# Double-buffering the kept rows of layers 0 and 1, with their channel sum and pooling moved one block later

A Trainium2 kernel in raw Bass, reviewed for correctness before it was run.

## The reference

~~~python
import numpy as np
import jax
import jax.numpy as jnp
def _softmax(x, axis=-1):
    return jax.nn.softmax(x, axis=axis)
def _gelu(x):
    return jax.nn.gelu(x, approximate=True)
def _silu(x):
    return jax.nn.silu(x)
def _sigmoid(x):
    return jax.nn.sigmoid(x)
def _layernorm(x, axis=-1, eps=1e-05):
    m = jnp.mean(x, axis=axis, keepdims=True)
    v = jnp.var(x, axis=axis, keepdims=True)
    return (x - m) / jnp.sqrt(v + eps)
def _scatter_add(tgt, idx, src, axis=0):
    return tgt.at[idx].add(src)
def _segment_sum(src, seg, n):
    return jax.ops.segment_sum(src, seg, n)
kernel_name = 'mk_rec_standalone_d1_rec_r8_23d28b'
def setup_inputs(seed: int=0):
    np.random.seed(seed)
    _w = jnp.asarray
    def _rec_inputs():
        import jax
        import jax.numpy as jnp
        _rk = jax.random.key(seed)
        r_inputs = -0.000611745 + 1.00059 * jax.random.normal(jax.random.fold_in(_rk, 1), (2048, 39, 16), jnp.float32)
        return r_inputs
    r_inputs = _rec_inputs()
    def _L0_rec_setup():
        import jax, jax.numpy as jnp
        import numpy as np
        B, M, K = (512, 39, 16)
        CIN_LAYERS = [128, 128, 128]
        key = jax.random.key(seed)
        ks = jax.random.split(key, 8)
        inputs = jax.random.normal(ks[0], (B, M, K), jnp.float32)
        params = {}
        h = M
        for i, f in enumerate(CIN_LAYERS):
            params[f'W{i}'] = jax.random.normal(ks[1 + 2 * i], (h * M, f), jnp.float32) * 0.05
            params[f'b{i}'] = jnp.zeros((f,), jnp.float32)
            h = f // 2
        out_size = sum((f // 2 for f in CIN_LAYERS))
        params['W_lin'] = jax.random.normal(ks[7], (out_size, 1), jnp.float32) * 0.05
        return {'inputs': inputs, **params}
    _L0_rec_all = _L0_rec_setup()
    _L0_rec_in = {k: v for k, v in _L0_rec_all.items() if k in ('W0', 'b0', 'W1', 'b1', 'W2', 'b2', 'W_lin')}
    del _L0_rec_all
    return {'r_inputs': r_inputs, 'L0_rec_W0': _L0_rec_in['W0'], 'L0_rec_b0': _L0_rec_in['b0'], 'L0_rec_W1': _L0_rec_in['W1'], 'L0_rec_b1': _L0_rec_in['b1'], 'L0_rec_W2': _L0_rec_in['W2'], 'L0_rec_b2': _L0_rec_in['b2'], 'L0_rec_W_lin': _L0_rec_in['W_lin']}
def reference(r_inputs, L0_rec_W0, L0_rec_b0, L0_rec_W1, L0_rec_b1, L0_rec_W2, L0_rec_b2, L0_rec_W_lin):
    import jax
    import jax.numpy as jnp
    def _L0_rec_ref(inputs, W0, b0, W1, b1, W2, b2, W_lin):
        import jax, jax.numpy as jnp
        import numpy as np
        B, M, K = (512, 39, 16)
        CIN_LAYERS = [128, 128, 128]
        Ws = [W0, W1, W2]
        bs = [b0, b1, b2]
        x0 = inputs
        prev = inputs
        results = []
        for i, f in enumerate(CIN_LAYERS):
            h = prev.shape[1]
            Wr = Ws[i].reshape(h, M, f)
            z = jax.nn.relu(jnp.einsum('bhk,bmk,hmf->bfk', prev, x0, Wr) + bs[i][None, :, None])
            half = f // 2
            results.append(z[:, :half])
            prev = z[:, half:]
        pooled = jnp.sum(jnp.concatenate(results, axis=1), axis=-1)
        return pooled @ W_lin
    y = _L0_rec_ref(r_inputs, L0_rec_W0, L0_rec_b0, L0_rec_W1, L0_rec_b1, L0_rec_W2, L0_rec_b2, L0_rec_W_lin)
    return y
_drawn_inputs = setup_inputs
def setup_inputs(seed=0):
    import zlib
    import numpy as np
    out = dict(_drawn_inputs(seed))
    spreads = {'L0_rec_b0': (0.0, 0.1), 'L0_rec_b1': (0.0, 0.1), 'L0_rec_b2': (0.0, 0.458)}
    factors = {}
    for name, (base, spread) in spreads.items():
        noise = np.random.default_rng([zlib.crc32(name.encode()), seed]).standard_normal(out[name].shape)
        drawn = base * np.exp(spread * noise) if base else spread * noise
        out[name] = jnp.asarray(drawn.astype(out[name].dtype))
    for name, factor in factors.items():
        out[name] = (out[name] * factor).astype(out[name].dtype)
    return out
~~~

## The kernel before

This version passed the check below.

~~~python
from contextlib import ExitStack
import concourse.bass as bass
from concourse import mybir
F32 = mybir.dt.float32
ALU = mybir.AluOpType
ACT = mybir.ActivationFunctionType
P = 128
QUAD = 32
BANK = 512
def cin_kernel(nc, x, w0, w0_mirror, w1, w2, b0, b1, b2, w_lin, out, dims):
    BATCH, M, K, F = dims
    HALF = F // 2
    NBLK = x.shape[0]
    NB = x.shape[2]
    BB = NB // K
    D = (M + 1) // 2
    DPC = P // M
    C0 = (D - 2) // DPC
    IC = M - QUAD
    ROWS0 = [DPC * M + (IC if c < 2 else 0) for c in range(C0)]
    QPT = P // QUAD
    T = M // QPT
    T2, T1 = T, T + 1
    CHUNKS = [(0, t) for t in range(T)] + [(0, T2)] + [(1, t) for t in range(T)] + [(0, T1)]
    CH = len(CHUNKS)
    ORDER = [CH - 1] + list(range(CH - 1))
    RUNS = [(0, 1), (1, 1), (2, 2), (4, 2), (6, 2), (8, 2), (10, 1), (11, 1), (12, 2), (14, 2), (16, 2), (18, 2)]
    RUN_OF = [n for n, (_, w) in enumerate(RUNS) for _ in range(w)]
    NR = len(RUNS)
    X0_GROUPS = [(0, 1), (1, 2), (2, 4), (4, C0)]
    XB_GROUPS = [(0, 1), (1, 3), (3, 5), (5, T)]
    NH = NB // BANK
    RING = 10
    U = 2
    assert NH == 2 and 2 * CH % RING == 0 and NBLK % U == 0 and HALF == 2 * QUAD and M == QPT * T + 3
    assert D == DPC * C0 + 2 and DPC * M + IC <= P
    STEPS = NBLK // U
    ROT_LOADS = [DPC + 1, DPC + 1, DPC, DPC]
    BC_T1, BC_T2 = len(XB_GROUPS), len(XB_GROUPS) + 1
    BC_LOADS = [QPT] * len(XB_GROUPS) + [1, 2]
    SMALL = 7
    TAIL_RUNS, TAIL = 8, 12
    LAST = NBLK - 1
    assert BATCH == P // QUAD * BANK
    with ExitStack() as ctx:
        def sb(name, shape):
            return ctx.enter_context(nc.sbuf_tensor(name, shape, F32))
        def ps(name, shape):
            return ctx.enter_context(nc.psum_tensor(name, shape, F32))
        def sem(name):
            return ctx.enter_context(nc.semaphore(name))
        w0_sb = sb("w0_sb", [P, C0 + 1, F])
        w1_sb = sb("w1_sb", [P, CH, F])
        w2_sb = sb("w2_sb", [P, CH, HALF])
        bias = sb("bias", [P, 3])
        wl_col = sb("wl_col", [P, 2])
        ones = sb("ones", [P, QUAD])
        x_rep = sb("x_rep", [P, NB])
        x_rot = sb("x_rot", [P, C0, NB])
        x_seed = sb("x_seed", [P, NB])
        x_rep_s = sb("x_rep_s", [P, BANK])
        x_rot_s = sb("x_rot_s", [P, BANK])
        x_bc = sb("x_bc", [P, U, T + 2, NB])
        prev = [[sb(f"prev{l}{a}", [P, NB]) for a in range(2)] for l in (1, 2)]
        prod = sb("prod", [P, RING, NB])
        w0m_sb = prod[:, RING - 1, 0:(C0 + 1) * F].rearrange("p (c f) -> p c f", f=F)
        res01 = sb("res01", [P, NB])
        res2 = sb("res2", [P, BANK])
        sum01 = sb("sum01", [P, BB])
        sum2 = sb("sum2", [P, BB])
        pool01 = sb("pool01", [P, BATCH])
        pool2 = sb("pool2", [P, BB + BATCH])
        y_sb = x_seed[:, 0:BANK]
        acc0 = ps("acc0", [P, NH, BANK])
        acc1 = ps("acc1", [P, NH, BANK])
        acc2 = ps("acc2", [P, BANK])
        acc_y = ps("acc_y", [P, BANK])
        w0_loaded = sem("w0_loaded")
        w0_cleared = sem("w0_cleared")
        w0_ready = sem("w0_ready")
        w1_loaded = sem("w1_loaded")
        w2_loaded = sem("w2_loaded")
        w2_ready = sem("w2_ready")
        small_loaded = sem("small_loaded")
        ones_ready = sem("ones_ready")
        split_loaded = sem("split_loaded")
        pairs_asked = sem("pairs_asked")
        rep_loaded = sem("rep_loaded")
        seed_cleared = sem("seed_cleared")
        seed_loaded = sem("seed_loaded")
        seed_spread = sem("seed_spread")
        rot_loaded = [sem(f"rot_loaded{g}") for g in range(len(X0_GROUPS))]
        bc_loaded = [[sem(f"bc_loaded{u}{g}") for g in range(len(XB_GROUPS) + 2)]
                     for u in range(U)]
        prod0_ready = sem("prod0_ready")
        prod_ready = sem("prod_ready")
        chunk_used = sem("chunk_used")
        split_used = sem("split_used")
        acc0_full = sem("acc0_full")
        prev_ready = [sem(f"prev{l}_ready") for l in (1, 2)]
        res01_ready = sem("res01_ready")
        res2_ready = sem("res2_ready")
        res2_cleared = sem("res2_cleared")
        sum01_ready = sem("sum01_ready")
        sum2_ready = sem("sum2_ready")
        pooled = sem("pooled")
        y_ready = sem("y_ready")
        y_copied = sem("y_copied")
        y_stored = sem("y_stored")
        block = ctx.enter_context(nc.Block())
        @block.sync
        def _(sp):
            def rows_of(i, first, ap, col=0):
                base = x[i, first:first + 1, col:NB]
                return bass.AP(tensor=base.tensor, offset=base.offset, ap=ap)
            def load_split(i):
                for h in range(NH):
                    rows = slice(HALF * h, HALF * h + HALF)
                    src = rows_of(i, IC, [[NB, QUAD], [0, 2], [1, BANK]], BANK * h)
                    sp.dma_start(x_rep_s[rows, :], src).then_inc(split_loaded, 16)
                    src = rows_of(i, IC + D - 2, [[NB, QUAD], [NB, 2], [1, BANK]], BANK * h)
                    sp.dma_start(x_rot_s[rows, :], src).then_inc(split_loaded, 16)
            def load_pairs(i):
                for r, n in ((0, 48), (48, 48), (96, ROWS0[0] - 96)):
                    sp.dma_start(x_rep[r:r + n, :], x[i, r % M:r % M + n, :]).then_inc(rep_loaded, 16)
                for g, (c0, c1) in enumerate(X0_GROUPS):
                    for d in range(DPC):
                        src = rows_of(i, DPC * c0 + d, [[NB, M], [DPC * NB, c1 - c0], [1, NB]])
                        sp.dma_start(x_rot[M * d:M * d + M, c0:c1, :], src).then_inc(rot_loaded[g], 16)
                    if g < 2:
                        src = x[i, D - 2 + g:D - 2 + g + IC, :]
                        sp.dma_start(x_rot[DPC * M:DPC * M + IC, g, :], src).then_inc(rot_loaded[g], 16)
            def load_bc(i, u):
                for g, (t0, t1) in enumerate(XB_GROUPS):
                    for q in range(QPT):
                        src = rows_of(i, QPT * t0 + q, [[0, QUAD], [QPT * NB, t1 - t0], [1, NB]])
                        sp.dma_start(x_bc[QUAD * q:QUAD * q + QUAD, u, t0:t1, :], src).then_inc(bc_loaded[u][g], 16)
                for q in range(2):
                    src = rows_of(i, QPT * T + q, [[0, HALF], [1, NB]])
                    sp.dma_start(x_bc[HALF * q:HALF * q + HALF, u, T2, :], src).then_inc(bc_loaded[u][BC_T2], 16)
                src = rows_of(i, M - 1, [[0, P], [1, NB]])
                sp.dma_start(x_bc[:, u, T1, :], src).then_inc(bc_loaded[u][BC_T1], 16)
            load_split(0)
            load_pairs(0)
            sp.dma_start(w1_sb[:], w1).then_inc(w1_loaded, 16)
            sp.dma_start(w2_sb[:], w2).then_inc(w2_loaded, 16)
            sp.wait_ge(split_used, 1)
            load_split(1)
            sp.wait_ge(acc0_full, 1)
            load_pairs(1)
            load_bc(1, 1)
            sp.wait_ge(split_used, 2)
            load_split(2)
            sp.wait_ge(acc0_full, 2)
            load_pairs(2)
            sp.wait_ge(prod_ready, 2 * NR)
            load_bc(2, 0)
            sp.wait_ge(split_used, 3)
            load_split(3)
            sp.wait_ge(acc0_full, 3)
            load_pairs(3)
            sp.wait_ge(prod_ready, 4 * NR)
            load_bc(3, 1)
            with sp.Fori(1, STEPS - 1) as j:
                for u in range(U):
                    i = j * U + u
                    sp.wait_ge(split_used, i + 2)
                    load_split(i + 2)
                    sp.wait_ge(acc0_full, i + 2)
                    sp.sem_inc(pairs_asked, 1)
                    load_pairs(i + 2)
                    sp.wait_ge(prod_ready, i * (2 * NR) + 2 * NR)
                    load_bc(i + 2, u)
            sp.wait_ge(y_copied, 1)
            y_rows = x_seed[0:P - QUAD + 1:QUAD, 0:BANK]
            sp.dma_start(out, y_rows).then_inc(y_stored, 16)
            sp.wait_ge(y_stored, 16)
        @block.vector
        def _(dve):
            def seed(t):
                rows = ((0, HALF, T), (HALF, P, T + 1)) if t == T2 else ((0, P, T + 2 if t == T1 else t),)
                for r0, r1, row in rows:
                    nc.vector.stream_shuffle(x_bc[r0:r1, 0, t, :], x_seed[r0:r1, :],
                                             [row] * QUAD).then_inc(seed_spread, 1)
            def product_split(i):
                dve.wait_ge(split_loaded, i * (32 * NH) + 32 * NH)
                nc.vector.tensor_tensor(x_rot_s[:], x_rot_s[:], x_rep_s[:], ALU.mult).then_inc(prod0_ready, 1)
            def products0(i, seeds=()):
                dve.wait_ge(rep_loaded, i * (16 * 3) + 16 * 3)
                for g, (c0, c1) in enumerate(X0_GROUPS):
                    dve.wait_ge(rot_loaded[g], i * (16 * ROT_LOADS[g]) + 16 * ROT_LOADS[g])
                    for c in range(c0, c1):
                        r = x_rot[0:ROWS0[c], c, :]
                        nc.vector.tensor_tensor(r, r, x_rep[0:ROWS0[c], :], ALU.mult).then_inc(prod0_ready, 1)
                        if c < len(seeds):
                            seed(seeds[c])
            def product(layer, n, u, phase=0):
                pos, w = RUNS[n]
                a, t = CHUNKS[ORDER[pos]]
                s = (phase + pos) % RING
                old, new = prev[layer - 1][a], x_bc[:, u, t, :]
                if w == 2:
                    twice = old[:].rearrange("p (o n) -> p o n", o=1).to_broadcast([P, w, NB])
                    mul = nc.vector.tensor_tensor(prod[:, s:s + w, :], twice, x_bc[:, u, t:t + w, :], ALU.mult)
                elif layer == 1 and t == T1:
                    for h in range(NH):
                        k, cols = slice(HALF * h, HALF * h + HALF), slice(BANK * h, BANK * h + BANK)
                        mul = nc.vector.tensor_tensor(prod[k, s, cols], old[k, cols], new[k, cols], ALU.mult)
                else:
                    mul = nc.vector.tensor_tensor(prod[:, s, :], old[:], new, ALU.mult)
                mul.then_inc(prod_ready, 1)
            def products1_seeded():
                spread = {0: 1, 1: 2, 2: 4, 3: 6, 4: 8, 5: 10, 6: 12}
                late = {2: (6,), 3: (7, 8), 4: (T2,)}
                for n, (pos, w) in enumerate(RUNS):
                    if n in spread:
                        dve.wait_ge(seed_spread, spread[n])
                    if pos in (0, 11):
                        dve.wait_ge(prev_ready[0], 1 if pos == 0 else 2)
                    dve.wait_ge(chunk_used, pos + w)
                    product(1, n, 0)
                    for t in late.get(n, ()):
                        seed(t)
            def products1(i, u, loads, first, phase=0):
                group = {t0: g for g, (t0, _) in enumerate(XB_GROUPS)}
                group[T1], group[T2] = BC_T1, BC_T2
                for n, (pos, w) in enumerate(RUNS):
                    a, t = CHUNKS[ORDER[pos]]
                    if a == 0 and t in group:
                        dve.wait_ge(bc_loaded[u][group[t]], loads * (16 * BC_LOADS[group[t]]))
                    if pos in (0, 11):
                        dve.wait_ge(prev_ready[0], i * 2 + (1 if pos == 0 else 2))
                    dve.wait_ge(chunk_used, first + pos + w)
                    product(1, n, u, phase)
            def products2(i, u, first, part=range(NR)):
                for n in part:
                    pos, w = RUNS[n]
                    if pos in (0, 11):
                        dve.wait_ge(prev_ready[1], i * 2 + (1 if pos == 0 else 2))
                    dve.wait_ge(chunk_used, first + pos + w)
                    product(2, n, u)
                    if n == TAIL_RUNS:
                        dve.wait_ge(res01_ready, i * 2 + 3)
                        channel_sum(sum01, res01).then_inc(sum01_ready, 1)
            def channel_sum(total, res):
                return nc.vector.tensor_reduce(total[:], res[:].rearrange("p (k b) -> p b k", b=BB),
                                               mybir.AxisListType.X, ALU.add)
            def channel_sum2(i):
                dve.wait_ge(res2_ready, i + 1)
                channel_sum(sum2, res2).then_inc(sum2_ready, 1)
            nc.vector.memset(ones[:], 1.0).then_inc(ones_ready, 1)
            nc.vector.memset(res2[:], 0.0).then_inc(res2_cleared, 1)
            dve.sem_inc(sum01_ready, 1)
            dve.wait_ge(w0_loaded, 32)
            nc.vector.memset(w0m_sb[0:M, 0, :], 0.0).then_inc(w0_cleared, 1)
            dve.wait_ge(w0_cleared, 1)
            nc.vector.tensor_tensor(w0_sb[:], w0_sb[:], w0m_sb, ALU.add).then_inc(w0_ready, 1)
            product_split(0)
            dve.wait_ge(seed_loaded, 16 * 2 * QPT)
            products0(0, [T1, 0, 1, 2, 3])
            seed(4)
            seed(5)
            products1_seeded()
            channel_sum2(0)
            product_split(1)
            products0(1)
            products2(0, 0, CH)
            product_split(2)
            products1(1, 1, 1, 2 * CH)
            channel_sum2(1)
            products0(2)
            products2(1, 1, 3 * CH)
            with dve.Fori(1, STEPS - 1) as j:
                for u in range(U):
                    i = j * U + u
                    product_split(i + 1)
                    products1(i, u, j + u, i * (2 * CH))
                    channel_sum2(i)
                    products0(i + 1)
                    products2(i, u, i * (2 * CH) + CH)
            n = (LAST - 1) * (2 * CH)
            product_split(LAST)
            products1(LAST - 1, 0, STEPS - 1, n)
            channel_sum2(LAST - 1)
            products0(LAST)
            products2(LAST - 1, 0, n + CH, range(TAIL_RUNS))
            products1(LAST, 1, STEPS, n + CH + TAIL, TAIL)
            products2(LAST - 1, 0, n + 2 * CH, range(TAIL_RUNS, NR))
            products2(LAST, 1, n + 3 * CH)
            channel_sum2(LAST)
            channel_sum2(NBLK)
            dve.wait_ge(y_ready, 1)
            nc.vector.tensor_copy(y_sb, acc_y[:]).then_inc(y_copied, 1)
        @block.gpsimd
        def _(pool):
            nc.gpsimd.memset(x_seed[:], 0.0).then_inc(seed_cleared, 1)
            pool.wait_ge(seed_cleared, 1)
            pool.wait_ge(w2_loaded, 16)
            nc.gpsimd.memset(w2_sb[HALF:P, CH - 1, :], 0.0).then_inc(w2_ready, 1)
        @block.tensor
        def _(pe):
            def split(acc, w, rhs, start, stop):
                for h in range(NH):
                    k = slice(HALF * h, HALF * h + HALF)
                    mm = nc.tensor.matmul(acc[:, h, :], w[k, :], rhs[h], start=start, stop=stop)
                return mm
            def full(acc, w, rhs, start, stop):
                for h in range(NH):
                    mm = nc.tensor.matmul(acc[:, h, :], w, rhs[:, BANK * h:BANK * h + BANK], start=start, stop=stop)
                return mm
            def keep_warm(n):
                for _ in range(n):
                    nc.tensor.matmul(acc_y[:], res2[:, 0:P], res2[:], start=True, stop=True)
            def layer0_split(i):
                pe.wait_ge(prod0_ready, i * (C0 + 1) + 1)
                split(acc0, w0_sb[:, C0, :], [x_rot_s[0:HALF, :], x_rot_s[HALF:P, :]],
                      True, False).then_inc(split_used, 1)
            def layer0(i):
                for c in range(C0):
                    pe.wait_ge(prod0_ready, i * (C0 + 1) + c + 2)
                    k = ROWS0[c]
                    mm = full(acc0, w0_sb[0:k, c, :], x_rot[0:k, c, :], False, c == C0 - 1)
                mm.then_inc(acc0_full, 1)
            def layer1(i, runs, phase=0, ahead=True):
                pe.wait_ge(res01_ready, i * 2 + 1)
                for pos, c in enumerate(ORDER):
                    pe.wait_ge(prod_ready, runs + RUN_OF[pos] + 1)
                    s = (phase + pos) % RING
                    if pos == 0:
                        split(acc1, w1_sb[:, c, :], [prod[0:HALF, s, 0:BANK], prod[HALF:P, s, BANK:NB]],
                              True, False).then_inc(chunk_used, 1)
                        if ahead:
                            pe.wait_ge(res01_ready, i * 2 + 2)
                            layer0_split(i + 1)
                    else:
                        full(acc1, w1_sb[:, c, :], prod[:, s, :], False, pos == CH - 1).then_inc(chunk_used, 1)
            def layer2(i, runs, part=range(CH)):
                pe.wait_ge(res2_ready, i + 1)
                for pos in part:
                    pe.wait_ge(prod_ready, runs + RUN_OF[pos] + 1)
                    for h in range(NH):
                        mm = nc.tensor.matmul(acc2[HALF * h:HALF * h + HALF, :], w2_sb[:, ORDER[pos], :],
                                              prod[:, pos % RING, BANK * h:BANK * h + BANK],
                                              start=(pos == 0), stop=(pos == CH - 1))
                    mm.then_inc(chunk_used, 1)
            pe.sem_inc(chunk_used, RING)
            pe.wait_ge(res2_cleared, 1)
            keep_warm(5)
            pe.wait_ge(w0_ready, 1)
            layer0_split(0)
            layer0(0)
            keep_warm(4)
            pe.wait_ge(w1_loaded, 16)
            layer1(0, 0, ahead=False)
            pe.wait_ge(res01_ready, 2)
            layer0_split(1)
            layer0(1)
            pe.wait_ge(w2_ready, 1)
            layer2(0, NR)
            layer1(1, 2 * NR)
            layer0(2)
            layer2(1, 3 * NR)
            with pe.Fori(1, STEPS - 1) as j:
                for u in range(U):
                    i = j * U + u
                    layer1(i, i * (2 * NR))
                    layer0(i + 1)
                    layer2(i, i * (2 * NR) + NR)
            n = (LAST - 1) * (2 * NR)
            layer1(LAST - 1, n)
            layer0(LAST)
            layer2(LAST - 1, n + NR, range(TAIL))
            layer1(LAST, n + NR + TAIL_RUNS, TAIL, ahead=False)
            layer2(LAST - 1, n + 2 * NR, range(TAIL, CH))
            layer2(LAST, n + 3 * NR)
            pe.wait_ge(ones_ready, 1)
            for g, (pool, skip) in enumerate(((pool01, 0), (pool2, BB))):
                pe.wait_ge(pooled, 2 * NBLK + g)
                for q in range(P // QUAD):
                    mm = nc.tensor.matmul(acc_y[QUAD * q:QUAD * q + QUAD, :], ones[:],
                                          pool[:, skip + BANK * q:skip + BANK * q + BANK],
                                          start=(g == 0), stop=(g == 1))
            mm.then_inc(y_ready, 1)
        @block.scalar
        def _(act):
            def spread(dst, acc, layer):
                src = acc[HALF:P, :, :].rearrange("p h n -> p (h n)")
                for g in range(2):
                    op = nc.scalar.activation(dst[0][HALF * g:HALF * g + HALF, :], src, ACT.Relu,
                                              bias=bias[HALF:P, layer:layer + 1])
                op.then_inc(prev_ready[layer], 1)
                for q in range(QPT):
                    h = HALF + QUAD * ((q + 1) % 2)
                    op = nc.scalar.activation(dst[1][QUAD * q:QUAD * q + QUAD, :],
                                              acc[h:h + QUAD, :, :].rearrange("p h n -> p (h n)"), ACT.Relu,
                                              bias=bias[h:h + QUAD, layer:layer + 1])
                op.then_inc(prev_ready[layer], 1)
            def keep01(acc, layer):
                nc.scalar.activation(res01[HALF * layer:HALF * layer + HALF, :],
                                     acc[0:HALF, :, :].rearrange("p h n -> p (h n)"), ACT.Relu,
                                     bias=bias[0:HALF, layer:layer + 1]).then_inc(res01_ready, 1)
            def evacuate0(i):
                act.wait_ge(acc0_full, i + 1)
                spread(prev[0], acc0, 0)
                act.wait_ge(sum01_ready, i + 1)
                keep01(acc0, 0)
            def evacuate1(i, used):
                act.wait_ge(chunk_used, used + RING)
                spread(prev[1], acc1, 1)
                keep01(acc1, 1)
            def evacuate2(i, used):
                act.wait_ge(chunk_used, used + RING)
                act.wait_ge(sum2_ready, i + 1)
                nc.scalar.activation(res2[:], acc2[:], ACT.Relu, bias=bias[:, 2:3]).then_inc(res2_ready, 1)
            def weigh(pool, column, total, g):
                act.wait_ge(small_loaded, 16 * SMALL)
                nc.scalar.activation(pool[:, bass.ds(column, BB)], total[:], ACT.Copy,
                                     scale=wl_col[:, g:g + 1]).then_inc(pooled, 1)
            def weigh01(i):
                act.wait_ge(sum01_ready, i + 2)
                weigh(pool01, i * BB, sum01, 0)
            def weigh2(i):
                act.wait_ge(sum2_ready, i + 1)
                weigh(pool2, i * BB, sum2, 1)
            act.dma_start(w0_sb[:], w0).then_inc(w0_loaded, 16)
            act.dma_start(w0m_sb, w0_mirror).then_inc(w0_loaded, 16)
            act.wait_ge(seed_cleared, 1)
            for q in range(QPT):
                base = x[0, q:q + 1, :]
                rows = bass.AP(tensor=base.tensor, offset=base.offset, ap=[[QPT * NB, T], [1, NB]])
                act.dma_start(x_seed[QUAD * q:QUAD * q + T, :], rows).then_inc(seed_loaded, 16)
                act.dma_start(x_seed[QUAD * q + T:QUAD * q + T + 3, :], x[0, QPT * T:M, :]).then_inc(seed_loaded, 16)
            act.dma_start(bias[:, 0:1], b0).then_inc(small_loaded, 16)
            act.dma_start(bias[:, 1:2], b1).then_inc(small_loaded, 16)
            for g in range(2):
                act.dma_start(bias[HALF * g:HALF * g + HALF, 2:3], b2[0:HALF, :]).then_inc(small_loaded, 16)
                act.dma_start(wl_col[HALF * g:HALF * g + HALF, 1:2],
                              w_lin[2 * HALF:3 * HALF, :]).then_inc(small_loaded, 16)
            act.dma_start(wl_col[:, 0:1], w_lin[0:2 * HALF, :]).then_inc(small_loaded, 16)
            act.sem_inc(res01_ready, 1)
            act.wait_ge(res2_cleared, 1)
            nc.scalar.activation(sum2[0:1, 0:1], res2[0:1, 0:1], ACT.Relu)
            act.sem_inc(res2_ready, 1)
            act.wait_ge(small_loaded, 16 * SMALL)
            evacuate0(0)
            with act.Fori(0, STEPS - 1) as j:
                for u in range(U):
                    i = j * U + u
                    weigh2(i)
                    evacuate1(i, i * (2 * CH) + CH)
                    evacuate0(i + 1)
                    weigh01(i)
                    evacuate2(i, i * (2 * CH) + 2 * CH)
            n = (LAST - 1) * (2 * CH)
            weigh2(LAST - 1)
            evacuate1(LAST - 1, n + CH)
            evacuate0(LAST)
            weigh01(LAST - 1)
            act.wait_ge(prod_ready, (LAST - 1) * (2 * NR) + 3 * NR)
            evacuate1(LAST, n + 2 * CH + TAIL)
            evacuate2(LAST - 1, n + 3 * CH)
            weigh2(LAST)
            weigh01(LAST)
            evacuate2(LAST, n + 4 * CH)
            weigh2(NBLK)
def kernel(r_inputs, L0_rec_W0, L0_rec_b0, L0_rec_W1, L0_rec_b1, L0_rec_W2, L0_rec_b2, L0_rec_W_lin):
    import numpy as np
    import concourse.bacc as bacc
    from concourse.bass_utils import run_bass_kernel_spmd
    x, W0, W1, W2 = (np.asarray(a) for a in (r_inputs, L0_rec_W0, L0_rec_W1, L0_rec_W2))
    BATCH, M, K = x.shape
    F = W0.shape[1]
    H = F // 2
    BB = 1024 // K
    D = (M + 1) // 2
    xb = x.reshape(BATCH // BB, BB, M, K).transpose(0, 2, 3, 1).reshape(BATCH // BB, M, K * BB)
    xb = np.concatenate([xb, xb[:, 0:D - 1]], axis=1)
    C0, IC = 6, M - 32
    c, p = np.meshgrid(np.arange(C0), np.arange(128), indexing="ij")
    extra = (p >= 3 * M) & (c < 2) & (p < 3 * M + IC)
    d, i = np.where(extra, D - 2 + c, 3 * c + np.minimum(p // M, 2)), p % M
    split = np.arange(128) % 64
    d = np.concatenate([d, D - 2 + split[None] % 2]).T
    i = np.concatenate([i, IC + split[None] // 2]).T
    W0 = W0.reshape(M, M, F)
    w0, w0_mirror = W0[i, (i + d) % M], W0[(i + d) % M, i]
    T = M // 4
    chunks = [(0, t) for t in range(T + 1)] + [(1, t) for t in range(T)] + [(0, T + 1)]
    q, r = np.divmod(np.arange(128), 32)
    h = np.stack([32 * ((q + a) % 2) + r for a, _ in chunks], axis=1)
    m = np.stack([4 * t + q if t < T else 4 * T + q // 2 if t == T else 0 * q + M - 1 for _, t in chunks], axis=1)
    w1, w2 = W1[h * M + m], W2[h * M + m][:, :, 0:H]
    ins = {"x": xb, "w0": w0, "w0_mirror": w0_mirror, "w1": w1, "w2": w2,
           "b0": np.asarray(L0_rec_b0).reshape(F, 1), "b1": np.asarray(L0_rec_b1).reshape(F, 1),
           "b2": np.asarray(L0_rec_b2).reshape(F, 1), "w_lin": np.asarray(L0_rec_W_lin)}
    nc = bacc.Bacc("TRN2", target_bir_lowering=False, num_devices=1, dynamic_dma_scratch_size=1024)
    arrays, args = {}, []
    for name, v in ins.items():
        arrays[name] = np.ascontiguousarray(v)
        args.append(nc.dram_tensor(name, v.shape, mybir.dt.from_np(v.dtype), kind="ExternalInput").ap())
    args.append(nc.dram_tensor("out", (4, BATCH // 4), F32, kind="ExternalOutput").ap())
    cin_kernel(nc, *args, (BATCH, M, K, F))
    r = run_bass_kernel_spmd(nc, [arrays], core_ids=[0])
    return r.results[0]["out"].reshape(BATCH, 1)
~~~

## The change

The kept halves of layers 0 and 1 get two alternating buffers. The second reuses `x_seed`, which is idle once the first block has been seeded, so no extra SBUF is needed. VectorE reduces block i-1 during block i, right after `products0`, instead of in the middle of `products2`. ScalarE weighs that sum one block later, so neither engine waits for a result that was only just produced.

~~~diff
--- before.py
+++ after.py
@@ -63,9 +63,9 @@
         x_bc = sb("x_bc", [P, U, T + 2, NB])
         prev = [[sb(f"prev{l}{a}", [P, NB]) for a in range(2)] for l in (1, 2)]
         prod = sb("prod", [P, RING, NB])
         w0m_sb = prod[:, RING - 1, 0:(C0 + 1) * F].rearrange("p (c f) -> p c f", f=F)
-        res01 = sb("res01", [P, NB])
+        res01 = [sb("res01", [P, NB]), x_seed]
         res2 = sb("res2", [P, BANK])
         sum01 = sb("sum01", [P, BB])
         sum2 = sb("sum2", [P, BB])
         pool01 = sb("pool01", [P, BATCH])
@@ -238,20 +238,20 @@
                     if pos in (0, 11):
                         dve.wait_ge(prev_ready[1], i * 2 + (1 if pos == 0 else 2))
                     dve.wait_ge(chunk_used, first + pos + w)
                     product(2, n, u)
-                    if n == TAIL_RUNS:
-                        dve.wait_ge(res01_ready, i * 2 + 3)
-                        channel_sum(sum01, res01).then_inc(sum01_ready, 1)
             def channel_sum(total, res):
                 return nc.vector.tensor_reduce(total[:], res[:].rearrange("p (k b) -> p b k", b=BB),
                                                mybir.AxisListType.X, ALU.add)
+            def channel_sum01(i, a):
+                dve.wait_ge(res01_ready, i * 2 + 3)
+                channel_sum(sum01, res01[a]).then_inc(sum01_ready, 1)
             def channel_sum2(i):
                 dve.wait_ge(res2_ready, i + 1)
                 channel_sum(sum2, res2).then_inc(sum2_ready, 1)
             nc.vector.memset(ones[:], 1.0).then_inc(ones_ready, 1)
             nc.vector.memset(res2[:], 0.0).then_inc(res2_cleared, 1)
-            dve.sem_inc(sum01_ready, 1)
+            dve.sem_inc(sum01_ready, 2)
             dve.wait_ge(w0_loaded, 32)
             nc.vector.memset(w0m_sb[0:M, 0, :], 0.0).then_inc(w0_cleared, 1)
             dve.wait_ge(w0_cleared, 1)
             nc.vector.tensor_tensor(w0_sb[:], w0_sb[:], w0m_sb, ALU.add).then_inc(w0_ready, 1)
@@ -268,27 +268,32 @@
             product_split(2)
             products1(1, 1, 1, 2 * CH)
             channel_sum2(1)
             products0(2)
+            channel_sum01(0, 0)
             products2(1, 1, 3 * CH)
             with dve.Fori(1, STEPS - 1) as j:
                 for u in range(U):
                     i = j * U + u
                     product_split(i + 1)
                     products1(i, u, j + u, i * (2 * CH))
                     channel_sum2(i)
                     products0(i + 1)
+                    channel_sum01(i - 1, 1 - u)
                     products2(i, u, i * (2 * CH) + CH)
             n = (LAST - 1) * (2 * CH)
             product_split(LAST)
             products1(LAST - 1, 0, STEPS - 1, n)
             channel_sum2(LAST - 1)
             products0(LAST)
+            channel_sum01(LAST - 2, 1)
             products2(LAST - 1, 0, n + CH, range(TAIL_RUNS))
             products1(LAST, 1, STEPS, n + CH + TAIL, TAIL)
             products2(LAST - 1, 0, n + 2 * CH, range(TAIL_RUNS, NR))
+            channel_sum01(LAST - 1, 0)
             products2(LAST, 1, n + 3 * CH)
             channel_sum2(LAST)
+            channel_sum01(LAST, 1)
             channel_sum2(NBLK)
             dve.wait_ge(y_ready, 1)
             nc.vector.tensor_copy(y_sb, acc_y[:]).then_inc(y_copied, 1)
         @block.gpsimd
@@ -394,21 +399,21 @@
                     op = nc.scalar.activation(dst[1][QUAD * q:QUAD * q + QUAD, :],
                                               acc[h:h + QUAD, :, :].rearrange("p h n -> p (h n)"), ACT.Relu,
                                               bias=bias[h:h + QUAD, layer:layer + 1])
                 op.then_inc(prev_ready[layer], 1)
-            def keep01(acc, layer):
-                nc.scalar.activation(res01[HALF * layer:HALF * layer + HALF, :],
+            def keep01(acc, layer, a):
+                nc.scalar.activation(res01[a][HALF * layer:HALF * layer + HALF, :],
                                      acc[0:HALF, :, :].rearrange("p h n -> p (h n)"), ACT.Relu,
                                      bias=bias[0:HALF, layer:layer + 1]).then_inc(res01_ready, 1)
-            def evacuate0(i):
+            def evacuate0(i, a):
                 act.wait_ge(acc0_full, i + 1)
                 spread(prev[0], acc0, 0)
                 act.wait_ge(sum01_ready, i + 1)
-                keep01(acc0, 0)
-            def evacuate1(i, used):
+                keep01(acc0, 0, a)
+            def evacuate1(i, a, used):
                 act.wait_ge(chunk_used, used + RING)
                 spread(prev[1], acc1, 1)
-                keep01(acc1, 1)
+                keep01(acc1, 1, a)
             def evacuate2(i, used):
                 act.wait_ge(chunk_used, used + RING)
                 act.wait_ge(sum2_ready, i + 1)
                 nc.scalar.activation(res2[:], acc2[:], ACT.Relu, bias=bias[:, 2:3]).then_inc(res2_ready, 1)
@@ -416,9 +421,9 @@
                 act.wait_ge(small_loaded, 16 * SMALL)
                 nc.scalar.activation(pool[:, bass.ds(column, BB)], total[:], ACT.Copy,
                                      scale=wl_col[:, g:g + 1]).then_inc(pooled, 1)
             def weigh01(i):
-                act.wait_ge(sum01_ready, i + 2)
+                act.wait_ge(sum01_ready, i + 3)
                 weigh(pool01, i * BB, sum01, 0)
             def weigh2(i):
                 act.wait_ge(sum2_ready, i + 1)
                 weigh(pool2, i * BB, sum2, 1)
@@ -441,28 +446,36 @@
             act.wait_ge(res2_cleared, 1)
             nc.scalar.activation(sum2[0:1, 0:1], res2[0:1, 0:1], ACT.Relu)
             act.sem_inc(res2_ready, 1)
             act.wait_ge(small_loaded, 16 * SMALL)
-            evacuate0(0)
-            with act.Fori(0, STEPS - 1) as j:
+            evacuate0(0, 0)
+            for i in range(U):
+                weigh2(i)
+                evacuate1(i, i, i * (2 * CH) + CH)
+                evacuate0(i + 1, 1 - i)
+                if i > 0:
+                    weigh01(i - 1)
+                evacuate2(i, i * (2 * CH) + 2 * CH)
+            with act.Fori(1, STEPS - 1) as j:
                 for u in range(U):
                     i = j * U + u
                     weigh2(i)
-                    evacuate1(i, i * (2 * CH) + CH)
-                    evacuate0(i + 1)
-                    weigh01(i)
+                    evacuate1(i, u, i * (2 * CH) + CH)
+                    evacuate0(i + 1, 1 - u)
+                    weigh01(i - 1)
                     evacuate2(i, i * (2 * CH) + 2 * CH)
             n = (LAST - 1) * (2 * CH)
             weigh2(LAST - 1)
-            evacuate1(LAST - 1, n + CH)
-            evacuate0(LAST)
+            evacuate1(LAST - 1, 0, n + CH)
+            weigh01(LAST - 2)
+            evacuate0(LAST, 1)
+            act.wait_ge(prod_ready, (LAST - 1) * (2 * NR) + 3 * NR)
+            evacuate1(LAST, 1, n + 2 * CH + TAIL)
             weigh01(LAST - 1)
-            act.wait_ge(prod_ready, (LAST - 1) * (2 * NR) + 3 * NR)
-            evacuate1(LAST, n + 2 * CH + TAIL)
             evacuate2(LAST - 1, n + 3 * CH)
             weigh2(LAST)
+            evacuate2(LAST, n + 4 * CH)
             weigh01(LAST)
-            evacuate2(LAST, n + 4 * CH)
             weigh2(NBLK)
 def kernel(r_inputs, L0_rec_W0, L0_rec_b0, L0_rec_W1, L0_rec_b1, L0_rec_W2, L0_rec_b2, L0_rec_W_lin):
     import numpy as np
     import concourse.bacc as bacc
~~~

## The check

The check is the build for the chip, then a run in the instruction-level simulator with its race detector on. The run must end, and the outputs must be finite and agree with the reference within bounds. The ways it can end:

A. it passes
B. a data race: two accesses to the same memory (SBUF, PSUM or DRAM) that nothing orders, a PSUM bank conflict among them
C. a semaphore race: a wait that different increments can meet, or an increment or clear that is not ordered with a wait and can change what the wait sees
D. deadlock or hang: instructions wait on each other for ever, whether the build finds the cycle, the simulator stops, or the run times out
E. NaN or inf turns up in an output or on the way
F. wrong values: finite, but they differ from the reference by more than the check allows
G. a read of memory that was never written or still holds another tile's data, or an access out of bounds
H. the build refuses the kernel: no space, an operand or instruction that the hardware rules do not allow, or a check of the builder such as low-precision accumulation
I. the chip stops the program with an error

## The review, before the run

Constants: NB = 1024, BB = 64, NBLK = 32, LAST = 31, CH = 20, NR = 12. The loops run i = 2..29.

**res01, two buffers.** ScalarE writes in `keep01`; VectorE reads in `channel_sum01`.
- Parity is consistent. Block i uses buffer i%2 in the prologue (`evacuate1(i, i, ...)`, `evacuate0(i + 1, 1 - i)`), in the loop (`u`, `1 - u`) and in the tail (30→0, 31→1). The sums match: 0→0, i-1→`1 - u`, 29→1, 30→0, 31→1.
- RAW: `res01_ready` starts at 1 and reaches 2i+2 after `evacuate0(i)` and 2i+3 after `evacuate1(i)`. The wait `i * 2 + 3` therefore covers both halves. The tail keeps the order 63, 64, 65, so the PE waits on this semaphore keep their meaning.
- WAR: `dve.sem_inc(sum01_ready, 2)` makes `channel_sum01(i)` reach i+3. `evacuate0(i)` waits for i+1, which is the sum of block i-2, the last reader of that buffer. The first two blocks pass on the initial 2.

**x_seed as buffer 1.**
- Early use: the last `seed(T2)` is in `products1_seeded`. The first overwrite is `evacuate0(1, 1)`, behind `acc0_full` ≥ 2. That needs `layer0(1)`, which needs `products0(1)`, later on VectorE than every seed. The Pool memset and the ScalarE DMAs are covered by `seed_cleared` and `seed_loaded`.
- Final use: `y_sb` is written after `channel_sum01(LAST, 1)` and after `y_ready`, which itself follows `weigh01(LAST)`.
- The shape [P, NB] matches. Both halves are fully written before any sum reads them.

**sum01, still a single buffer. This deserves the least trust.** In the loop, `weigh01(i - 1)` now comes after `evacuate1(i)`, so the `res01_ready` wait in `channel_sum01(i)` no longer shows that the old sum has been read. Something else must order the overwrite.
- Loop: `channel_sum01(i)` runs in trip i+1 after `channel_sum2(i + 1)`, which waits `res2_ready` ≥ i+2. Only `evacuate2(i)` brings that count, and it follows `weigh01(i - 1)` on ScalarE. Closed.
- Block 29: `channel_sum2(30)` waits for `evacuate2(29)`, after `weigh01(28)`. Closed.
- Block 30: `products1(LAST, ...)` waits `prev_ready[0]` ≥ 63. That comes from `evacuate0(LAST, 1)`, and `weigh01(LAST - 2)` has been moved ahead of it. Closed.
- Block 31: `channel_sum2(LAST)` needs `res2_ready` ≥ 32 from `evacuate2(30)`, after `weigh01(30)`. Closed.

`weigh01(i)` waits i+3, which is exactly its own sum.

**Deadlock.**
- `evacuate0(i+1)` needs `channel_sum01(i-1)`, which follows `products0(i+1)` and waits only for `evacuate1(i-1)`.
- In the tail, `weigh01(30)` precedes `evacuate2(30)`. Its sum follows the rest of `products2(30)`. Those products need ring slots freed by `layer1(31)`, which needs no later ScalarE step. `layer2(31)` then gets `res2_ready` = 32.
- `weigh01(31)` needs 34, from the sum after `channel_sum2(31)`. `evacuate2(31)` already precedes it, so `channel_sum2(32)` can finish too.

**pooled.** There are 33 `weigh2` calls and 32 `weigh01` calls, 65 in all. `weigh01(LAST)` is the 64th and `weigh2(NBLK)` the 65th, matching the waits `2 * NBLK + g`. Pool columns 0..31 are each written once.

**sum2 and res2.** `weigh2(i)` still precedes `evacuate2(i)`, including in the tail, so `sum2` stays protected.

**PSUM.** The order among the accumulator evacuations is unchanged, and so are the PE waits that release acc0, acc1 and acc2.

**Build.** No allocation is added. The new runtime expression `i - 1` gives column (2j+u-1)·64, between 64 and 1792 for j = 1..14, inside `pool01`. Its lowering is the only new builder feature.

**Numerics.** The reductions and scaling are the same as before.

Chances: A 90, B 4, C 1, D 2, E 0.5, F 1, G 0.5, H 1, I 0.
Forecast: A

## The result

The version passed the check.

## An earlier try

An earlier version of this change failed with a data race:

~~~text
RaceCondition: Single-core race (core 0)
WRITE(sum01) without proper synchronization with prior op READ(sum01) which is Activation instruction #550, but this WRITE is only synchronized with Activation instructions through #548.
Prior Instruction I-2431 : ACT Activation wait:S[small_loaded]>=112 out=[dt.float32@pool01_set+1856:[[2048, 128], [1, 64]]] in=[dt.float32@sum01_set:[[64, 128], [1, 64]], 0, dt.float32@wl_col_set:[[2, 128], [1, 1]], 0] func=ActivationFunctionType.Copy  update:S[pooled]++1
Current Instruction I-1136 : DVE TensorReduce wait:S[res01_ready]>=63 out=[dt.float32@sum01_set:[[64, 128], [1, 64]]] in=[dt.float32@res01_set:[[1024, 128], [1, 64], [64, 16]]] op=AluOpType.add axis=AxisListType.X  update:S[sum01_ready]++1
~~~

From that version to this one:

~~~diff
--- before.py
+++ after.py
@@ -466,8 +466,8 @@
             n = (LAST - 1) * (2 * CH)
             weigh2(LAST - 1)
             evacuate1(LAST - 1, 0, n + CH)
+            weigh01(LAST - 2)
             evacuate0(LAST, 1)
-            weigh01(LAST - 2)
             act.wait_ge(prod_ready, (LAST - 1) * (2 * NR) + 3 * NR)
             evacuate1(LAST, 1, n + 2 * CH + TAIL)
             weigh01(LAST - 1)
~~~

## Which parts matter

Each of these was run through the same check:

- the change without its part at lines 67 to 244 (from `res01 = sb("res01", [P, NB])`) of the kernel before: was refused by the build ("ValueError: Input dims and shape must have the same length. input_dims = [["p"], ["k", "b"]], input_shape = [1024] /   line 178, in cin_kernel: @block.vector /   line 275, in _: channel_sum01(0, 0)")

## Why

The riskiest place is `sum01`: it keeps one buffer while `res01` gets two. VectorE overwrites it in `channel_sum01`; ScalarE reads it in `weigh01`. The wait inside the writer, `dve.wait_ge(res01_ready, i * 2 + 3)`, shows only that block i's rows are complete. It says nothing about the previous sum having been read.

**The earlier try decides this.** Its report names a write of `sum01` waiting on `S[res01_ready]>=63`. By `i * 2 + 3` that is block 30, or `channel_sum01(LAST - 1, 0)`. The unprotected read goes to `pool01_set+1856`, and 1856 / 64 = 29, so it is `weigh01(LAST - 2)`. That call stood after `evacuate0(LAST, 1)`.

`res01_ready` reaches 63 at `evacuate1(LAST - 1, 0, n + CH)`, before that read. The other link is `products1(LAST, ...)`, which waits on `prev_ready[0]` for 63 and then 64. The last of the six activations in `spread` raises it to 64. In the failed version one `keep01` followed, then `weigh01`. That fits the report: the read is #550 and the write is synchronized through #548.

Moving `weigh01(LAST - 2)` ahead of `evacuate0(LAST, 1)` puts the read in front of those activations, so the same wait now covers it. The printed diff between the two versions holds no other edit, and the outcome changed from a race to a pass.

**Elsewhere `sum01` rests on another chain.** In the loop, `channel_sum2(i + 1)` precedes `channel_sum01(i, ...)` and waits for `res2_ready` ≥ i+2. `evacuate2(i)` supplies that count after `weigh01(i - 1)`. For block 31, `channel_sum2(LAST)` needs 32 from `evacuate2(LAST - 1, ...)`, which follows `weigh01(LAST - 1)`. Block 30 is the exception: no `channel_sum2` lies between its sum and block 29's.

**`res01`.** `evacuate0(i, a)` waits for `sum01_ready` ≥ i+1. With `dve.sem_inc(sum01_ready, 2)`, the sum of block i-2 brings exactly that, and it is the last reader of that buffer.

If the initial count had stayed 1 (not run), the kernel would stall early:
- ScalarE in `evacuate0(1, 1)` would wait for 2, which only `channel_sum01(0, 0)` brings.
- VectorE reaches that sum after `products1(1, 1, 1, 2 * CH)`, which at position 11 needs `chunk_used` ≥ 52.
- TensorE, after position 0 of `layer1(1, ...)`, has brought it to 51. It then waits for `res01_ready` ≥ 4 from the held `keep01`.

**`weigh01`.** It waits for i+3, the count its own sum brings. In the tail, leaving i+2 (not run) would let it through one sum early.

**`x_seed` as second buffer.** The first `keep01` into it follows `acc0_full` ≥ 2, hence `products0(1)`, which stands after every `seed` on VectorE. The final `y_sb` copy follows `channel_sum01(LAST, 1)`.

The run with the part at lines 67 to 244 left out was refused in `channel_sum01(0, 0)` with `input_shape = [1024]`. It shows only that the list of buffers and its indexed uses belong together. The other edges were not removed one by one, and no run above shows whether the delay saves time.

## On a chip

No run on a chip is shown. The block-30 edge lets a later ScalarE activation's increment stand for an earlier read; the Trainium skill, "PSUM — Partial Sum Buffer", calls ScalarE's queue strict FIFO and says engine-attached updates fire on completion, which supports it. Whether the new order behaves the same under real timing rests on nothing shown.

## The review in hindsight

The forecast was right. The deciding step was to doubt `sum01` rather than the newly doubled `res01`, and to look for an ordering edge separately for the loop and for blocks 29, 30 and 31. For block 30 the review rested the edge on `weigh01(LAST - 2)` standing ahead of `evacuate0(LAST, 1)`. The earlier try confirms exactly that: with the two calls swapped, the detector reported the write of block 30's sum against the read of block 29's.

The review cites `prev_ready[0]` ≥ 63 there, which is enough once the read stands ahead of `evacuate0(LAST, 1)`. The same `products1` call also waits for 64 at position 11, and that stronger count fits the report's "through #548".

## What to carry to other kernels

When a change double-buffers a producer and moves its consumer a block later, check the buffers downstream that stayed single: an ordering edge they got from the old position may be gone. Find the write-after-read edge again for the loop and for every peeled tail block, since the tail may lack the wait that protects the loop. Where a later instruction's increment is the proof that a read is done, the read must come before that instruction in its engine's order; here one call placed after `evacuate0` instead of before it was a race.
